# A change to a kernel

A Trainium2 kernel in raw Bass. Each change is traced through the code before it is run; then its result is given, and at the end why.

## The inputs

From the reference program:

~~~python
kernel_name = 'mk_seq_postln_d1_jaxref_r4_52b46f'
~~~

The reference program's inputs, by name, type and shape:

~~~text
L0_attn_x: float32 [4, 2048, 256]
L0_attn_Wq: float32 [256, 256]
L0_attn_bq: float32 [256]
L0_attn_Wk: float32 [256, 64]
L0_attn_bk: float32 [64]
L0_attn_Wv: float32 [256, 64]
L0_attn_bv: float32 [64]
L0_attn_Wo: float32 [256, 256]
L0_attn_bo: float32 [256]
L0_ffn_gate_w: float32 [32, 256]
L0_ffn_e_bias: float32 [32]
L0_ffn_up_w: float32 [32, 128, 256]
L0_ffn_down_w: float32 [32, 256, 128]
L0_ffn_shared_up_w: float32 [512, 256]
L0_ffn_shared_down_w: float32 [256, 512]
~~~

## The kernel

This version passes the check below. Parts that the changes do not touch are left out, as marked.

~~~python
import numpy as np
import concourse.bass as bass
from concourse import mybir
from concourse.alu_op_type import AluOpType as ALU
from contextlib import ExitStack
B, T, D = 4, 2048, 256
NH, NG, DH = 16, 4, 16
HPG = NH // NG
NE, FI, NSH = 32, 128, 512
NX = NE + NSH // FI
NGR, EPG, TOPG, TOPK = 8, 4, 4, 6
EPS = 1e-5
P = 128
C = D // P
NT = T // P
CH = 512
TPC = CH // P
NC = T // CH
QKV = D + 2 * NG * DH
QK = D + NG * DH
ROW = 64
M_ROW = 3 * DH
# ... lines 23 to 28 stand in the diff
    ACT = mybir.ActivationFunctionType
    AX = mybir.AxisListType
    ctx = ExitStack()
    with ctx:
        def sb(name, shape, dt, where=ctx):
            return where.enter_context(nc.sbuf_tensor(name, shape, dt))
        def pb(name, shape, dt, where):
            return where.enter_context(nc.psum_tensor(name, shape, dt))
        def sems(where, *names):
            return [where.enter_context(nc.semaphore(n)) for n in names]
        up_w = sb("up_w", [P, NX, C, 2, FI], f16)
        dn_w = sb("dn_w", [P, NX, 2 * D], f16)
        qkv_w = sb("qkv_w", [P, C, 2, QKV], f16)
        wo_w = sb("wo_w", [P, C, 2 * D], f16)
        gate_w = sb("gate_w", [P, C, 2, NE], f16)
        cos_t = sb("cos_t", [P, NT, DH], f32)
        sin_t = sb("sin_t", [P, NT, DH], f32)
        b_qkv = sb("b_qkv", [P, QKV], f32)
        b_o = sb("b_o", [P, D], f32)
        b_e = sb("b_e", [P, NE], f32)
        id32 = sb("id32", [P, P], f32)
        id16 = sb("id16", [P, P], f16)
        idb = sb("idb", [P, P], bf16)
        fut = sb("fut", [P, P], bf16)
        attn = sb("attn", [P, NT * D], f32)
        xhl = attn[:, :].bitcast(f16).rearrange("p (s c t) -> p s c t", s=2, c=C)
        def retire(names):
            numbers = [s.num for s in names]
            assert numbers == list(range(numbers[0], numbers[0] + len(numbers)))
            nc.all_engine_barrier(sems_to_clear=range(numbers[0], numbers[0] + len(numbers)))
        st = ExitStack()
        with st:
# ... lines 61 to 64 left out
            s_const, s_wup, s_wdn, s_small, s_whi, s_wlo = S = sems(
# ... lines 66 to 80 left out
            def _(sp):
                sp.dma_start(s_stage[:, qo:oo], wqkv).then_inc(s_small, 16)
                sp.dma_start(s_stage[:, oo:go], wo).then_inc(s_small, 16)
                sp.dma_start(s_stage[:, go:go + C * NE], gate).then_inc(s_small, 16)
                sp.dma_start(w_stage[:, 0:n_up], up).then_inc(s_wup, 16)
                sp.dma_start(w_stage[:, n_up:2 * n_up], down).then_inc(s_wdn, 16)
                for dst, src in consts:
                    sp.dma_start(dst, src).then_inc(s_const, 16)
                sp.wait_ge(s_const, 16 * len(consts))
            @block.scalar
            def _(act):
                for s, src, scale, hi, _lo in splits:
                    act.wait_ge(s, 48 if s is s_small else 16)
                    nc.scalar.activation(hi, src, ACT.Copy, scale=scale).then_inc(s_whi, 1)
            @block.vector
            def _(dve):
                for n, (s, src, scale, hi, lo) in enumerate(splits):
                    dve.wait_ge(s_whi, n + 1)
                    nc.vector.scalar_tensor_tensor(out=lo, in0=src, scalar=scale, in1=hi,
                                                   op0=ALU.mult, op1=ALU.subtract).then_inc(s_wlo, 1)
                dve.wait_ge(s_wlo, len(splits))
            del block
            nblk = S
        retire(nblk)
        with nc.Fori(0, B) as b:
            qkv_ctx = ExitStack()
# ... lines 107 to 116 stand in the diff
                x1t = sb("x1t", [P, 2, C, T], f16, ffn_ctx)
                ct = sb("ct", [P, T], f16, ffn_ctx)
                sel_w = sb("sel_w", [P, NX, P], f16, ffn_ctx)
                route(nc, sb, pb, sems, retire, b, x, select, sel_w, attn, wo_w, b_o, gate_w, b_e, id32, id16, x1, x1t, ct)
                with nc.Fori(0, NC) as n:
                    experts(nc, sb, pb, sems, retire, b, n, up_w, dn_w, sel_w, x1, x1t, ct, out)
def w_v(ap, width):
    return ap.rearrange("p (c n) -> p c n", n=width)
def project(nc, sb, pb, sems, retire, b, xt, xhl, qkv_w, b_qkv, cos_t, sin_t, id16, qs, ks, vs):
    f32, f16 = mybir.dt.float32, mybir.dt.float16
    ACT = mybir.ActivationFunctionType
    ph = ExitStack()
    with ph:
        xs = [sb(f"xs{n}", [P, C, CH], f32, ph) for n in range(2)]
        qkv = [sb(f"qkv{n}", [P, QKV], f32, ph) for n in range(2)]
        rc = [sb(f"rc{n}", [P, QK], f32, ph) for n in range(2)]
        rs = [sb(f"rs{n}", [P, QK], f32, ph) for n in range(2)]
        rot = [sb(f"rot{n}", [P, QK], f32, ph) for n in range(2)]
        qt = [sb(f"qt{n}", [P, NH * ROW], f16, ph) for n in range(2)]
        kt = [sb(f"kt{n}", [P, NG * 2 * P], f16, ph) for n in range(2)]
# ... lines 137 to 149 stand in the diff
            return qt[n][:, :].rearrange("p (h r) -> p h r", r=ROW)
        def k_rows(n, par, at):
            return kt[n][:, :].rearrange("p (g c) -> p g c", g=NG)[:, :, par * (P + ROW) + at:par * (P + ROW) + at + DH]
        ph2 = ExitStack()
        with ph2:
            block = ph2.enter_context(nc.Block())
            @block.sync
            def _(sp):
                for c in range(NC):
                    if c >= 2:
                        sp.wait_ge(s_xlo, c - 1)
                    sp.dma_start(xs[c % 2][:, :, :], xt[bass.ds(b, 1), :, :, c * CH:(c + 1) * CH].rearrange("o p c t -> p (o c) t")
                                 ).then_inc(s_x[c % 2], 16)
            @block.tensor
            def _(pe):
                for s in range(NT + 2):
                    if s < NT:
                        i = s
                        pe.wait_ge(s_xlo, i // TPC + 1)
                        if i >= 2:
                            pe.wait_ge(s_qkv, i - 1)
                        n = 0
                        for c in range(C):
                            for xp, wp in ((0, 0), (0, 1), (1, 0)):
                                mm = nc.tensor.matmul(pj[i % 2][:, 0:QKV], xhl[:, xp, c, i * P:(i + 1) * P], qkv_w[:, c, wp, :],
                                                      start=(n == 0), stop=(n == 3 * C - 1))
                                n += 1
                        mm.then_inc(s_proj, 1)
                    if s >= 2:
                        i = s - 2
                        pe.wait_ge(s_lo, 2 * i + 2 * 1)
                        if i >= 2:
                            pe.wait_ge(s_tqe, i - 1)
                            pe.wait_ge(s_tke, i - 1)
                        for j in range(8):
                            nc.tensor.transpose(tq[i % 2][:, j * P:(j + 1) * P], qt[i % 2][:, j * P:(j + 1) * P], id16[:, :])
                        for j in range(8):
                            mm = nc.tensor.transpose(tk[i % 2][:, j * P:(j + 1) * P], kt[i % 2][:, j * P:(j + 1) * P], id16[:, :])
                        mm.then_inc(s_tr, 1)
            @block.gpsimd
            def _(pool):
                for n in range(2):
                    nc.gpsimd.memset(qt[n][:, :].bitcast(f32), 0.0)
                    nc.gpsimd.memset(kt[n][:, :].bitcast(f32), 0.0).then_inc(s_set, 1)
                pool.wait_ge(s_set, 2)
                for n in range(2):
                    for par in range(2):
# ... lines 197 to 203 stand in the diff
                        pool.wait_ge(s_rot, i - 1)
                    for o in range(2):
                        src = qkv[i % 2][:, 0:QK].rearrange("p (h d e) -> p h d e", e=2, d=DH // 2)[:, :, :, 1 - o]
                        dst = rs[i % 2][:, :].rearrange("p (h d e) -> p h d e", e=2, d=DH // 2)[:, :, :, o]
                        sn = sin_t[:, i:i + 1, :].rearrange("p o (d e) -> p o d e", e=2)[:, :, :, o].to_broadcast([P, NH + NG, DH // 2])
                        nc.gpsimd.tensor_tensor(dst, src, sn, ALU.mult).then_inc(s_rs, 1)
            @block.scalar
            def _(act):
                def split(c):
                    act.wait_ge(s_x[c % 2], 16 * (c // 2 + 1))
                    nc.scalar.activation(xhl[:, 0, :, c * CH:(c + 1) * CH], xs[c % 2][:, :, :], ACT.Copy).then_inc(s_xhi, 1)
                split(0)
                act.wait_ge(s_set, 6)
                for s in range(1, NT + 4):
                    if s % TPC == 2 and s // TPC + 1 < NC:
                        split(s // TPC + 1)
# ... lines 220 to 226 stand in the diff
                        qh = heads(rot[i % 2][:, 0:D])
                        kh = heads(rot[i % 2][:, D:QK])
                        nc.scalar.activation(q_rows(i % 2)[:, :, 0:DH], qh, ACT.Copy).then_inc(s_hi, 1)
                        nc.scalar.activation(q_rows(i % 2)[:, :, DH:2 * DH], qh, ACT.Copy).then_inc(s_hi, 1)
                        for par in range(2):
                            nc.scalar.activation(k_rows(i % 2, par, 0), kh, ACT.Copy).then_inc(s_hi, 1)
                            nc.scalar.activation(k_rows(i % 2, par, 2 * DH), kh, ACT.Copy).then_inc(s_hi, 1)
                    if s >= 4:
                        i = s - 4
                        act.wait_ge(s_tr, i + 1)
                        nc.scalar.activation(ksv[:, :, i * P:(i + 1) * P], tk[i % 2][:, :].rearrange("p (j t) -> p j t", t=P),
                                             ACT.Copy).then_inc(s_tke, 1)
            @block.vector
            def _(dve):
                def split(c):
                    dve.wait_ge(s_xhi, c + 1)
                    nc.vector.tensor_tensor(xhl[:, 1, :, c * CH:(c + 1) * CH], xs[c % 2][:, :, :],
                                            xhl[:, 0, :, c * CH:(c + 1) * CH], ALU.subtract).then_inc(s_xlo, 1)
                split(0)
                for s in range(NT + 4):
                    if s % TPC == 2 and s // TPC + 1 < NC:
                        split(s // TPC + 1)
                    if s < NT:
                        i = s
                        dve.wait_ge(s_proj, i + 1)
                        if i >= 2:
                            dve.wait_ge(s_v, i - 1)
                            dve.wait_ge(s_rs, 2 * (i - 1))
                        nc.vector.tensor_tensor(qkv[i % 2][:, :], pj[i % 2][:, 0:QKV], b_qkv[:, :], ALU.add).then_inc(s_qkv, 1)
                        dve.wait_ge(s_qkv, i + 1)
                        if i >= 2:
                            dve.wait_ge(s_rot, i - 1)
                        cs = cos_t[:, i:i + 1, :].to_broadcast([P, NH + NG, DH])
                        nc.vector.tensor_tensor(heads(rc[i % 2][:, :]), heads(qkv[i % 2][:, 0:QK]), cs, ALU.mult).then_inc(s_rc, 1)
                    if 1 <= s <= NT:
                        i = s - 1
                        dve.wait_ge(s_rs, 2 * (i + 1))
                        dve.wait_ge(s_rc, i + 1)
                        if i >= 2:
                            dve.wait_ge(s_hi, 6 * (i - 1))
                            dve.wait_ge(s_lo, 2 * (i - 1))
                        nc.vector.tensor_tensor(rot[i % 2][:, :], rc[i % 2][:, :], rs[i % 2][:, :], ALU.add).then_inc(s_rot, 1)
                    if 2 <= s < NT + 2:
                        i = s - 2
                        dve.wait_ge(s_hi, 6 * (i + 1))
                        nc.vector.tensor_tensor(q_rows(i % 2)[:, :, 2 * DH:3 * DH], heads(rot[i % 2][:, 0:D]),
                                                q_rows(i % 2)[:, :, 0:DH], ALU.subtract).then_inc(s_lo, 1)
                        kr = kt[i % 2][:, :].rearrange("p (g c) -> p g c", g=NG)
                        klo = bass.AP(kr.tensor, kr.offset + DH, [kr.ap[0], [2 * P, NG], [P + ROW, 2], [1, DH]])
                        khi = bass.AP(kr.tensor, kr.offset, [kr.ap[0], [2 * P, NG], [P + ROW, 2], [1, DH]])
                        kh = rot[i % 2][:, D:QK].rearrange("p (g o d) -> p g o d", g=NG, o=1).to_broadcast([P, NG, 2, DH])
                        nc.vector.tensor_tensor(klo, kh, khi, ALU.subtract).then_inc(s_lo, 1)
                    if s >= 4 - 1:
                        i = s - 3
                        if i < NT:
                            dve.wait_ge(s_tr, i + 1)
# ... lines 283 to 519 stand in the diff
    dve.wait_ge(s_st, n + 1)
    nc.vector.bn_aggr(mv, st).then_inc(s_mv, 1)
    dve.wait_ge(s_sd, n + 1)
    nc.vector.reciprocal(rstd, sd).then_inc(s_rs, 1)
    dve.wait_ge(s_rs, n + 1)
def route(nc, sb, pb, sems, retire, b, x, select, sel_w, attn, wo_w, b_o, gate_w, b_e, id32, id16, x1, x1t, ct):
    f32, f16 = mybir.dt.float32, mybir.dt.float16
    ACT = mybir.ActivationFunctionType
    AX = mybir.AxisListType
    ph = ExitStack()
    with ph:
        xin = sb("xin", [P, NT, D], f32, ph)
        ah = [sb(f"ah{n}", [P, D], f16, ph) for n in range(2)]
        al = [sb(f"al{n}", [P, D], f16, ph) for n in range(2)]
        y0 = [sb(f"y0{n}", [P, D], f32, ph) for n in range(2)]
# ... lines 535 to 560 left out
        (s_x, s_xb, s_at, s_ah, s_al, s_w, s_y0, s_y1, s_st, s_mv, s_sd, s_eps, s_rs, s_n, s_xt, s_xh, s_xl, s_lg, s_sig, s_r, s_c0, s_ct, s_cte, s_sel) = S = sems(
# ... lines 562 to 565 left out
        with ph2:
            block = ph2.enter_context(nc.Block())
            @block.sync
            def _(sp):
                sp.dma_start(xin[:, :, :], x[bass.ds(b, 1), :, :].rearrange("o (i p) c -> p (o i) c", p=P)).then_inc(s_x, 16)
                sp.dma_start(sel_w[:, :, :], select).then_inc(s_sel, 16)
                sp.wait_ge(s_sel, 16)
            @block.gpsimd
            def _(pool):
# ... lines 575 to 582 left out
            def _(pe):
                for s in range(NT + 4):
                    if s < NT:
# ... lines 586 to 588 left out
                        for c in range(C):
                            mm = nc.tensor.transpose(ap_[i % 2][:, c * P:(c + 1) * P], attn[:, i * D + c * P:i * D + (c + 1) * P], id32[:, :])
                        mm.then_inc(s_at, 1)
                    if 1 <= s <= NT:
# ... lines 593 to 598 left out
                        for c in range(C):
                            mm = nc.tensor.matmul(wp_[i % 2][:, 0:D], al[i % 2][:, c * P:(c + 1) * P], wo_w[:, c, 0:D],
                                                  start=False, stop=(c == C - 1))
                        mm.then_inc(s_w, 1)
                    if 3 <= s < NT + 3:
# ... lines 604 to 607 left out
                        for c in range(C):
                            mm = nc.tensor.transpose(xp_[i % 2][:, c * P:(c + 1) * P], x1[:, i * D + c * P:i * D + (c + 1) * P], id32[:, :])
                        mm.then_inc(s_xt, 1)
                    if s >= 4:
# ... lines 612 to 614 left out
                        for c in range(C):
                            for xh, wh in ((0, 0), (0, 1), (1, 0)):
                                mm = nc.tensor.matmul(lg[:, i * NE:(i + 1) * NE], x1t[:, xh, c, i * P:(i + 1) * P], gate_w[:, c, wh, :],
                                                      start=(n == 0), stop=(n == 3 * C - 1))
                                n += 1
                        mm.then_inc(s_lg, 1)
                for half in range(2):
# ... lines 622 to 624 left out
                    for n in range(8):
                        mm = nc.tensor.transpose(cp[:, n * P:(n + 1) * P], cst[:, half * 8 + n, :], id16[:, :])
                    mm.then_inc(s_lg, 1)
            @block.scalar
            def _(act):
                for s in range(NT + 4):
                    if s < NT:
# ... lines 632 to 635 left out
                        nc.scalar.activation(ah[i % 2][:, :], ap_[i % 2][:, 0:D], ACT.Copy).then_inc(s_ah, 1)
                    if 2 <= s < NT + 2:
# ... lines 638 to 641 left out
                        if i >= 2:
                            act.wait_ge(s_rs, i - 1)
                        nc.scalar.activation(sd[i % 2][:, :], mv[i % 2][:, 1:2], ACT.Sqrt, bias=eps[:, :]).then_inc(s_sd, 1)
                    if 3 <= s < NT + 3:
                        i = s - 3
                        act.wait_ge(s_xt, i + 1)
                        nc.scalar.activation(x1t[:, 0, :, i * P:(i + 1) * P], xp_[i % 2][:, 0:D].rearrange("p (c t) -> p c t", c=C),
                                             ACT.Copy).then_inc(s_xh, 1)
# ... lines 650 to 656 left out
            def _(dve):
# ... lines 658 to 682 left out
                done = [0]
# ... lines 684 to 732 left out
def experts(nc, sb, pb, sems, retire, b, n, up_w, dn_w, sel_w, x1, x1t, ct, out):
    f32, f16 = mybir.dt.float32, mybir.dt.float16
    ACT = mybir.ActivationFunctionType
    NB = 3
    ph = ExitStack()
    with ph:
# ... lines 739 to 755 left out
        (s_z, s_r, s_r2, s_cb, s_h, s_hi, s_lo, s_dn, s_t0, s_t1, s_t2, s_st, s_mv, s_sd, s_eps, s_rs, s_n, s_out) = S = sems(
            ph, "e_z", "e_r", "e_r2", "e_cb", "e_h", "e_hi", "e_lo", "e_dn", "e_t0", "e_t1", "e_t2", "e_st", "e_mv", "e_sd", "e_epsd", "e_rs",
            "e_n", "e_out")
# ... lines 759 to 763 left out
        with ph2:
            block = ph2.enter_context(nc.Block())
            @block.tensor
            def _(pe):
                for s in range(NX + 2):
                    if s < NX:
# ... lines 770 to 773 left out
                        for c in range(C):
                            for xh, wh in ((0, 0), (1, 0), (0, 1)):
                                mm = nc.tensor.matmul(z[e % 2][:, :], up_w[:, e, c, wh, :], x1t[:, xh, c, cols],
                                                      start=(k == 0), stop=(k == 3 * C - 1))
                                k += 1
                        mm.then_inc(s_z, 1)
# ... lines 780 to 782 left out
                    if s >= 2:
                        e = s - 2
                        pe.wait_ge(s_lo, e + 1)
                        for k in range(TPC):
                            nc.tensor.matmul(o[k][:, :], hh[e % NB][:, k * P:(k + 1) * P], dn_w[:, e, :], start=(e == 0), stop=False)
                            mm = nc.tensor.matmul(o[k][:, 0:D], hl[e % NB][:, k * P:(k + 1) * P], dn_w[:, e, 0:D],
                                                  start=False, stop=(e == NX - 1))
                        mm.then_inc(s_dn, 1)
            @block.scalar
            def _(act):
                for s in range(NX + 1):
# ... lines 794 to 799 left out
                    if s >= 1:
# ... lines 801 to 804 left out
                        nc.scalar.activation(hh[e % NB][:, :], h[e % NB][:, :], ACT.Copy).then_inc(s_hi, 1)
                act.wait_ge(s_dn, NX)
                for k in range(TPC):
                    nc.scalar.activation(t0[k][:, :], o[k][:, D:2 * D], ACT.Copy, scale=un).then_inc(s_t0, 1)
                act.wait_ge(s_eps, 1)
                for k in range(TPC):
                    act.wait_ge(s_mv, k + 1)
                    if k >= 2:
                        act.wait_ge(s_rs, k - 1)
                    nc.scalar.activation(sd[k % 2][:, :], mv[k % 2][:, 1:2], ACT.Sqrt, bias=eps[:, :]).then_inc(s_sd, 1)
            @block.gpsimd
            def _(pool):
                nc.gpsimd.memset(eps[:, :], EPS).then_inc(s_eps, 1)
                for e in range(NX):
# ... lines 819 to 821 left out
                    nc.gpsimd.tensor_tensor(r2[e % NB][:, :], r[e % NB][:, :], r[e % NB][:, :], ALU.mult).then_inc(s_r2, 1)
            @block.vector
            def _(dve):
                for s in range(NX + 1):
                    if s < NX:
# ... lines 827 to 829 left out
                        if e >= NB:
                            dve.wait_ge(s_lo, e - NB + 1)
                        nc.vector.tensor_tensor(h[e % NB][:, :], r2[e % NB][:, :], cb[e % 2][:, :], ALU.mult).then_inc(s_h, 1)
                    if s >= 1:
                        e = s - 1
                        dve.wait_ge(s_hi, e + 1)
                        if e >= NB:
                            dve.wait_ge(s_dn, e - NB + 1)
                        nc.vector.tensor_tensor(hl[e % NB][:, :], h[e % NB][:, :], hh[e % NB][:, :], ALU.subtract).then_inc(s_lo, 1)
                for k in range(TPC):
# ... lines 840 to 842 left out
                    nc.vector.scalar_tensor_tensor(out=t1[k % 2][:, :], in0=o[k][:, 0:D], scalar=un, in1=t0[k][:, :],
                                                   op0=ALU.mult, op1=ALU.add).then_inc(s_t1, 1)
# ... lines 845 to 847 left out
                    nc.vector.tensor_tensor(t2[k % 2][:, :], t1[k % 2][:, :], x1[:, bass.ds(n * (TPC * D) + k * D, D)], ALU.add).then_inc(s_t2, 1)
                    dve.wait_ge(s_t2, k + 1)
                    norm_steps(nc, dve, t2[k % 2][:, :], st[k % 2][:, :], mv[k % 2][:, :], sd[k % 2][:, :], rstd[k % 2][:, :], s_st, s_mv, s_sd, s_rs, k)
                    nc.vector.tensor_scalar(yo[:, k, :], t2[k % 2][:, :], mv[k % 2][:, 0:1], rstd[k % 2][:, :],
                                            ALU.subtract, ALU.mult).then_inc(s_n, 1)
            @block.sync
            def _(sp):
                for k in range(TPC):
                    sp.wait_ge(s_n, k + 1)
                    sp.dma_start(outv[:, bass.ds(b * NT + n * TPC + k, 1), :], yo[:, k:k + 1, :]).then_inc(s_out, 16)
                sp.wait_ge(s_out, 16 * TPC)
        retire(S)
def kernel(**inputs):
# ... lines 861 to 864 left out
    def rows(w):
        return w.reshape(C, P, -1).transpose(1, 0, 2)
# ... lines 867 to 870 left out
    arrays = {
        "x": a["attn_x"],
        "xt": a["attn_x"].reshape(B, T, C, P).transpose(0, 3, 2, 1),
        "wqkv": rows(np.concatenate([a["attn_Wq"], a["attn_Wk"], a["attn_Wv"]], axis=1)),
        "bqkv": every(np.concatenate([a["attn_bq"], a["attn_bk"], a["attn_bv"]])),
        "wo": rows(a["attn_Wo"]),
        "bo": every(a["attn_bo"]),
        "gate": rows(a["ffn_gate_w"].T),
# ... lines 879 to 882 left out
    pos = np.arange(T, dtype=np.float32)[:, None]
    freq = np.exp(-(np.arange(0, DH, 2, dtype=np.float32) / DH) * np.log(np.float32(10000.0)))
    angle = pos * freq
    cos = np.repeat(np.cos(angle), 2, axis=1)
    sin = np.stack([-np.sin(angle), np.sin(angle)], axis=-1).reshape(T, DH)
    tiles = lambda t: t.reshape(NT, P, DH).transpose(1, 0, 2).astype(np.float32)
    select = np.zeros((P, NX, P), np.float16)
    for e in range(NX):
        select[e, e] = select[NX + e, e] = 1.0
    arrays |= {
        "rope_cos": tiles(cos), "rope_sin": tiles(sin),
        "eye32": np.eye(P, dtype=np.float32), "eye16": np.eye(P, dtype=np.float16), "eyeb": np.eye(P, dtype=ml_dtypes.bfloat16),
        "future": np.where(np.arange(P)[None, :] > np.arange(P)[:, None], -1e30, 0.0).astype(ml_dtypes.bfloat16),
        "select": select,
    }
    nc = _bacc.Bacc("TRN2", target_bir_lowering=False, num_devices=1)
    aps = {}
    for name, v in arrays.items():
        arrays[name] = v = np.ascontiguousarray(v)
        aps[name] = nc.dram_tensor(name, v.shape, mybir.dt.from_np(v.dtype), kind="ExternalInput").ap()
    aps["out"] = nc.dram_tensor("out", (B, T, D), mybir.dt.float32, kind="ExternalOutput").ap()
    layer(nc, **aps)
    return _run(nc, [arrays], core_ids=[0]).results[0]["out"]
~~~

## The check

Each version is built for the chip and then run in the instruction-level simulator with its race detector on. The run must end, and the outputs must be finite and agree with the reference within bounds. A version can fail by a data race, a semaphore race, a deadlock, NaN or inf, wrong values, a read of memory that it has not written, or a refusal by the build. The simulator fills memory that was never written with NaN and refuses most reads of bytes that still belong to an earlier tile. The race detector takes semaphore waits and drains, with what follows from them, as order. Queue order serves between TensorE's matmuls and transposes, except in the row-tile case below; on another engine it does not order a compute instruction's write after an earlier compute instruction's read, whatever the distance. It also counts as data races, when nothing orders them, two engines on one PSUM bank and 32-partition quadrant, reads included; two matmuls from different row tiles of one tiling mode into one bank and quadrant; and two Pool instructions in which different Q7 cores both read or both write the same 16 partitions, the cores being counted from each operand's start partition. A wait on an engine's compute instruction covers its earlier compute instructions. Most reads of SBUF or PSUM bytes last written under another tensor's name are refused, padding included.

## Change 1, to the kernel above

~~~diff
--- before.py
+++ after.py
@@ -23,6 +23,7 @@
 M_ONE = 64.0
 W_UP, W_DN, W_GATE, H_SCALE = 64.0, 64.0, 16.0, 16.0
 BIG = 3.0e38
+AHEAD = (32, 56, 104, 160)
 def layer(nc, x, xt, wqkv, bqkv, wo, bo, gate, ebias, up, down, rope_cos, rope_sin,
           eye32, eye16, eyeb, future, select, out):
     f32, f16, bf16 = mybir.dt.float32, mybir.dt.float16, mybir.dt.bfloat16
@@ -107,10 +108,9 @@
             with qkv_ctx:
                 qs = sb("qs", [P, (NH // 2) * T], f16, qkv_ctx)
                 ks = sb("ks", [P, 2 * NG * T], f16, qkv_ctx)
-                vs = sb("vs", [P, NT, NG * 32], f32, qkv_ctx)
+                vs = sb("vs", [P, NT, NG * DH], f32, qkv_ctx)
                 project(nc, sb, pb, sems, retire, b, xt, xhl, qkv_w, b_qkv, cos_t, sin_t, id16, qs, ks, vs)
-                with nc.Fori(0, NG) as g:
-                    attend(nc, sb, pb, sems, retire, g, qs, ks, vs, attn, id32, id16, idb, fut)
+                attend(nc, sb, pb, sems, retire, qs, ks, vs, attn, id32, id16, idb, fut)
             ffn_ctx = ExitStack()
             with ffn_ctx:
                 x1 = sb("x1", [P, NT * D], f32, ffn_ctx)
@@ -137,13 +137,12 @@
         pj = [pb(f"pj{n}", [P, 512], f32, ph) for n in range(2)]
         tq = [pb(f"tq{n}", [P, 1024], f16, ph) for n in range(2)]
         tk = [pb(f"tk{n}", [P, 1024], f16, ph) for n in range(2)]
-        (s_x0, s_x1, s_xhi, s_xlo, s_proj, s_qkv, s_rc, s_rs, s_rot, s_hi, s_v, s_lo, s_tr, s_tqe, s_tke, s_one, s_set) = S = sems(
+        (s_x0, s_x1, s_xhi, s_xlo, s_proj, s_qkv, s_rc, s_rs, s_rot, s_hi, s_v, s_lo, s_tr, s_tqe, s_tke, s_set) = S = sems(
             ph, "p_x0", "p_x1", "p_xhi", "p_xlo", "p_proj", "p_qkv", "p_rc", "p_rs", "p_rot", "p_hi", "p_v", "p_lo",
-            "p_tr", "p_tqe", "p_tke", "p_one", "p_set")
+            "p_tr", "p_tqe", "p_tke", "p_set")
         s_x = [s_x0, s_x1]
         qsv = qs[:, :].rearrange("p (j t) -> p j t", t=T)
         ksv = ks[:, :].rearrange("p (j t) -> p j t", t=T)
-        vsv = vs[:, :, :].rearrange("p i (g c) -> p i g c", c=32)
         def heads(ap):
             return ap.rearrange("p (h d) -> p h d", d=DH)
         def q_rows(n):
@@ -197,7 +196,6 @@
                         at = par * (P + ROW) + M_ROW
                         ones = kt[n][:, :].rearrange("p (g c) -> p g c", g=NG)[:, :, at:at + 2]
                         nc.gpsimd.memset(ones, M_ONE).then_inc(s_set, 1)
-                nc.gpsimd.memset(vsv[:, :, :, DH:32], 1.0).then_inc(s_one, 1)
                 for i in range(NT):
                     pool.wait_ge(s_qkv, i + 1)
                     if i >= 2:
@@ -220,7 +218,7 @@
                     if s - 1 < NT:
                         i = s - 1
                         act.wait_ge(s_qkv, i + 1)
-                        nc.scalar.activation(vsv[:, i, :, 0:DH], heads(qkv[i % 2][:, QK:QKV]), ACT.Copy).then_inc(s_v, 1)
+                        nc.scalar.activation(vs[:, i, :], qkv[i % 2][:, QK:QKV], ACT.Copy).then_inc(s_v, 1)
                         act.wait_ge(s_rot, i + 1)
                         if i >= 2:
                             act.wait_ge(s_tr, i - 1)
@@ -283,237 +281,260 @@
                             nc.vector.tensor_copy(qsv[:, :, i * P:(i + 1) * P],
                                                   tq[i % 2][:, :].rearrange("p (j t) -> p j t", t=P)).then_inc(s_tqe, 1)
         retire(S)
-def attend(nc, sb, pb, sems, retire, g, qs, ks, vs, attn, id32, id16, idb, fut):
+def attend(nc, sb, pb, sems, retire, qs, ks, vs, attn, id32, id16, idb, fut):
     f32, f16 = mybir.dt.float32, mybir.dt.float16
     ACT = mybir.ActivationFunctionType
     AX = mybir.AxisListType
-    NP = 3
-    units, blocks = [], []
+    NP, NSC = 4, 4
+    units, done = [], []
     for J in range(NC):
-        u = []
         for tt in range(TPC):
             width = (J * TPC + tt + 1) * P
-            pieces = [(0, min(width, 1024))] + ([(1024, width - 1024)] if width > 1024 else [])
             for h in range(HPG):
-                for n, (c0, w) in enumerate(pieces):
-                    u.append((tt, h, n, c0, w, n == len(pieces) - 1))
-        units.append(u)
-        blocks.append(TPC * (J + 1))
-    def share(J, j):
-        if J + 1 >= NC:
-            return []
-        steps = max(1, blocks[J] - 2)
-        u = units[J + 1]
-        return u[len(u) * min(j, steps) // steps:len(u) * min(j + 1, steps) // steps]
+                for n in range(-(-width // CH)):
+                    w = min(CH, width - n * CH)
+                    units.append((J, tt, h, n, n * CH, w, n * CH + w == width))
+        done.append(len(units))
+    NU = len(units)
+    steps = [(J, j) for J in range(NC) for j in range(TPC * (J + 1))]
+    NK = len(steps)
+    at_start = [AHEAD[0], AHEAD[1], AHEAD[2], AHEAD[3], NU + AHEAD[0]]
+    assert all(at_start[J] >= done[J] for J in range(NC))
+    def unit_plan():
+        plan = []
+        for k, (J, j) in enumerate(steps):
+            a, z, n = at_start[J], at_start[J + 1], TPC * (J + 1)
+            lo, hi = a + (z - a) * j // n, a + (z - a) * (j + 1) // n
+            plan.append((list(range(lo, hi)), [c for c in range(2 * NC) if lo < done[c % NC] + NU * (c // NC) <= hi]))
+        return plan
+    plan = unit_plan()
+    first = at_start[0]
+    first_rows = [c for c in range(NC) if done[c] <= first]
+    n_first = len(first_rows)
+    assert sum(len(u) for u, _ in plan) == NU
     ph = ExitStack()
     with ph:
         pt = [sb(f"pt{n}", [P, HPG, CH], f32, ph) for n in range(NP)]
         vg = sb("vg", [P, NT, 32], f32, ph)
-        mxp = [sb(f"mxp{n}", [P, 2, TPC * HPG], f32, ph) for n in range(2)]
+        mxp = [sb(f"mxp{n}", [P, NC, TPC * HPG], f32, ph) for n in range(2)]
         mrow = [sb(f"mrow{n}", [P, TPC * HPG, 2], f16, ph) for n in range(2)]
+        mcol = [sb(f"mcol{n}", [P, TPC * HPG], f32, ph) for n in range(2)]
         mt = [sb(f"mt{n}", [2 * HPG, CH], f16, ph) for n in range(2)]
-        ot = [sb(f"ot{n}", [P, CH], f32, ph) for n in range(2)]
-        rec = [sb(f"rec{n}", [P, TPC, HPG], f32, ph) for n in range(2)]
-        mx = [pb(f"mx{n}", [P, 1024], f32, ph) for n in range(2)]
-        sc = [pb(f"sc{n}", [P, CH], f32, ph) for n in range(2)]
+        ot = sb("ot", [P, CH], f32, ph)
+        rec = sb("rec", [P, TPC, HPG], f32, ph)
+        mx = [pb(f"mx{n}", [P, CH], f32, ph) for n in range(2)]
+        sc = [pb(f"sc{n}", [P, CH], f32, ph) for n in range(NSC)]
         pv = pb("pv", [P, CH], f32, ph)
         misc = pb("misc", [P, 1024], f16, ph)
         misc32 = misc[:, :].bitcast(f32)
-        (s_mx, s_red, s_mrow, s_comb, s_mhi, s_mt, s_mte, s_m, s_sc, s_ex, s_msk, s_pv, s_oe, s_otr, s_on, s_rec, s_vg) = S = sems(
-            ph, "a_mx", "a_red", "a_mrow", "a_comb", "a_mhi", "a_mt", "a_mte", "a_m", "a_sc", "a_ex", "a_msk", "a_pv",
-            "a_oe", "a_otr", "a_on", "a_rec", "a_vg")
-        n_two = [0, 0, 1, 2]
+        (s_mx, s_red, s_comb, s_mhi, s_mrow, s_mt, s_mte, s_m, s_sc, s_ex, s_msk, s_pv, s_oe, s_otr, s_on, s_rec, s_vg, s_one) = S = sems(
+            ph, "a_mx", "a_red", "a_comb", "a_mhi", "a_mrow", "a_mt", "a_mte", "a_m", "a_sc", "a_ex", "a_msk", "a_pv",
+            "a_oe", "a_otr", "a_on", "a_rec", "a_vg", "a_one")
+        RED0, EX0, PV0 = len(mx), NSC, NP
         at = attn[:, :].rearrange("p (i c) -> p i c", c=D)
+        def buf(c):
+            return c % 2
         ph2 = ExitStack()
         with ph2:
             block = ph2.enter_context(nc.Block())
             @block.sync
             def _(sp):
-                for J in range(NC):
-                    sp.wait_ge(s_mte, J + 1)
+                def send(g, J, c):
+                    sp.wait_ge(s_mte, c + 1)
                     for par in range(2):
                         for q in range(2):
                             r = (par * 2 + q) * 2
-                            sp.dma_start(qs[ROW * par + M_ROW:ROW * par + M_ROW + 2, bass.ds(g * (2 * T) + q * T + J * CH, CH)],
+                            sp.dma_start(qs[ROW * par + M_ROW:ROW * par + M_ROW + 2, bass.ds(g * (2 * T) + (q * T + J * CH), CH)],
                                          mt[J % 2][r:r + 2, :]).then_inc(s_m, 16)
-                sp.wait_ge(s_m, 64 * NC)
+                with sp.Fori(0, NG) as g:
+                    for J in range(NC):
+                        send(g, J, g * NC + J)
+                sp.wait_ge(s_m, 64 * NC * NG)
             @block.tensor
             def _(pe):
-                n_mx, u_sc, n_pv, n_diag = [0], [0], [0], [0]
-                def maximum(J, unit):
-                    tt, h, _n, c0, w, last = unit
-                    k = n_mx[0]
-                    if k >= 2:
-                        pe.wait_ge(s_red, k - 1)
-                    lhsT = qs[:, bass.ds(g * (2 * T) + (h // 2) * T + (J * TPC + tt) * P, P)]
-                    for c in range(0, w, CH):
-                        cw = min(CH, w - c)
-                        diag = last and c + cw == w
-                        mm = nc.tensor.matmul(mx[k % 2][:, c:c + cw], lhsT,
-                                              ks[:, bass.ds(g * (2 * T) + (h % 2) * T + c0 + c, cw)], start=True, stop=not diag)
-                        if diag:
-                            mm = nc.tensor.matmul(mx[k % 2][:, w - P:w], idb[:, :], fut[:, :], start=False, stop=True)
+                def maximum(g, n):
+                    J, tt, h, _n, c0, w, last = units[n % NU]
+                    pe.wait_ge(s_red, g * NU + (n + 1))
+                    off = (n // NU) * 2 * T
+                    out = mx[n % 2]
+                    mm = nc.tensor.matmul(out[:, 0:w], qs[:, bass.ds(g * (2 * T) + (off + (h // 2) * T + (J * TPC + tt) * P), P)],
+                                          ks[:, bass.ds(g * (2 * T) + (off + (h % 2) * T + c0), w)], start=True, stop=not last)
+                    if last:
+                        mm = nc.tensor.matmul(out[:, w - P:w], idb[:, :], fut[:, :], start=False, stop=True)
                     mm.then_inc(s_mx, 1)
-                    n_mx[0] += 1
-                def maximum_rows(J):
-                    pe.wait_ge(s_mrow, J + 1)
-                    if J >= 1:
-                        pe.wait_ge(s_mte, J)
-                    if J >= 2:
-                        pe.wait_ge(s_on, J - 1)
+                def maximum_rows(g, c, n_out):
+                    pe.wait_ge(s_mrow, g * NC + (c + 1))
+                    pe.wait_ge(s_mte, g * NC + c)
+                    pe.wait_ge(s_on, g * NC + n_out)
                     for tt in range(TPC):
                         mm = nc.tensor.transpose(misc[0:2 * HPG, tt * P:(tt + 1) * P],
-                                                 mrow[J % 2][:, tt * HPG:(tt + 1) * HPG, :].rearrange("p a b -> p (a b)"), id16[:, :])
+                                                 mrow[buf(c)][:, tt * HPG:(tt + 1) * HPG, :].rearrange("p a b -> p (a b)"), id16[:, :])
                     mm.then_inc(s_mt, 1)
-                def scores(J, j, h):
+                def scores(g, k, h):
+                    J, j = steps[k]
                     r = max(0, j - TPC * J) * P
-                    u = u_sc[0]
-                    if u >= 2:
-                        pe.wait_ge(s_ex, u - 1)
-                    nc.tensor.matmul(sc[u % 2][:, 0:CH - r], ks[:, bass.ds(g * (2 * T) + (h % 2) * T + j * P, P)],
-                                     qs[:, bass.ds(g * (2 * T) + (h // 2) * T + J * CH + r, CH - r)],
+                    u = HPG * k + h
+                    pe.wait_ge(s_ex, g * (HPG * NK) + (u + 1))
+                    nc.tensor.matmul(sc[u % NSC][:, 0:CH - r], ks[:, bass.ds(g * (2 * T) + ((h % 2) * T + j * P), P)],
+                                     qs[:, bass.ds(g * (2 * T) + ((h // 2) * T + J * CH + r), CH - r)],
                                      start=True, stop=True).then_inc(s_sc, 1)
-                    u_sc[0] += 1
-                def values(J, j):
-                    k = n_pv[0]
+                def values(g, k):
+                    J, j = steps[k]
                     r = max(0, j - TPC * J) * P
                     if j >= TPC * J:
-                        n_diag[0] += 1
-                        pe.wait_ge(s_msk, n_diag[0])
+                        pe.wait_ge(s_msk, g * (NC * TPC) + (J * TPC + j - TPC * J + 1))
                     else:
-                        pe.wait_ge(s_ex, 4 * (k + 1))
-                    if j == 0 and J >= 1:
-                        pe.wait_ge(s_oe, J)
+                        pe.wait_ge(s_ex, g * (HPG * NK) + (EX0 + HPG * (k + 1)))
+                    if j == 0:
+                        pe.wait_ge(s_oe, g * NC + J)
                     for h in range(HPG):
                         mm = nc.tensor.matmul(pv[32 * h:32 * h + 32, r:CH], vg[:, j, :], pt[k % NP][:, h, r:CH],
-                                              start=(j == 0), stop=(j == blocks[J] - 1), tile_position=(0, 32 * h))
+                                              start=(j == 0), stop=(j == TPC * (J + 1) - 1), tile_position=(0, 32 * h))
                     mm.then_inc(s_pv, 1)
-                    n_pv[0] += 1
-                def outputs(J):
-                    pe.wait_ge(s_oe, J + 1)
-                    pe.wait_ge(s_mte, min(J + 2, NC))
-                    if J >= 1:
-                        pe.wait_ge(s_on, J)
+                def outputs(g, J, n_rows):
+                    pe.wait_ge(s_oe, g * NC + (J + 1))
+                    pe.wait_ge(s_mte, g * NC + n_rows)
+                    pe.wait_ge(s_on, g * NC + J)
                     for tt in range(TPC):
-                        mm = nc.tensor.transpose(misc32[:, tt * P:(tt + 1) * P], ot[J % 2][:, tt * P:(tt + 1) * P], id32[:, :])
+                        mm = nc.tensor.transpose(misc32[:, tt * P:(tt + 1) * P], ot[:, tt * P:(tt + 1) * P], id32[:, :])
                     mm.then_inc(s_otr, 1)
-                for unit in units[0]:
-                    maximum(0, unit)
-                maximum_rows(0)
-                pe.wait_ge(s_vg, 1)
-                before = None
-                for J in range(NC):
-                    pe.wait_ge(s_m, 64 * (J + 1))
-                    for j in range(blocks[J]):
-                        scores(J, j, 0)
-                        scores(J, j, 1)
-                        if before is not None:
-                            values(*before)
-                        before = (J, j)
-                        scores(J, j, 2)
-                        scores(J, j, 3)
-                        for unit in share(J, j):
-                            maximum(J + 1, unit)
-                        if j == blocks[J] - 2 and J + 1 < NC:
-                            maximum_rows(J + 1)
+                def group(g, more):
+                    rows, n_rows, n_out = [], n_first, 0
+                    for k, (J, j) in enumerate(steps):
+                        if j == 0:
+                            pe.wait_ge(s_m, g * (64 * NC) + 64 * (J + 1))
+                        if k == 0:
+                            pe.wait_ge(s_vg, g + 1)
+                        scores(g, k, 0)
+                        scores(g, k, 1)
+                        if k > 0:
+                            values(g, k - 1)
+                        scores(g, k, 2)
+                        scores(g, k, 3)
+                        for c in rows:
+                            maximum_rows(g, c, n_out)
+                            n_rows += 1
+                        us, rows = plan[k]
+                        if not more:
+                            us, rows = [n for n in us if n < NU], [c for c in rows if c < NC]
+                        for n in us:
+                            maximum(g, n)
                         if j == 1 and J >= 1:
-                            outputs(J - 1)
-                values(*before)
-                outputs(NC - 1)
+                            outputs(g, J - 1, n_rows)
+                            n_out += 1
+                    values(g, NK - 1)
+                    for c in rows:
+                        maximum_rows(g, c, n_out)
+                        n_rows += 1
+                    outputs(g, NC - 1, n_rows)
+                for n in range(first):
+                    maximum(0, n)
+                for c in first_rows:
+                    maximum_rows(0, c, 0)
+                with pe.Fori(0, NG - 1) as g:
+                    group(g, True)
+                group(NG - 1, False)
             @block.scalar
             def _(act):
-                k = 0
-                def rows_out(J):
-                    act.wait_ge(s_mt, J + 1)
-                    if J >= 2:
-                        act.wait_ge(s_m, 64 * (J - 1))
-                    nc.scalar.activation(mt[J % 2][:, :], misc[0:2 * HPG, 0:CH], ACT.Copy).then_inc(s_mte, 1)
-                def output_out(J, k):
-                    act.wait_ge(s_pv, k)
-                    if J >= 2:
-                        act.wait_ge(s_otr, J - 1)
-                    nc.scalar.activation(ot[J % 2][:, :], pv[:, :], ACT.Copy).then_inc(s_oe, 1)
-                rows_out(0)
-                for J in range(NC):
-                    for j in range(blocks[J]):
+                def rows_out(g, c):
+                    act.wait_ge(s_mt, g * NC + (c + 1))
+                    if c >= 2:
+                        act.wait_ge(s_m, g * (64 * NC) + 64 * (c - 1))
+                    nc.scalar.activation(mt[buf(c)][:, :], misc[0:2 * HPG, 0:CH], ACT.Copy).then_inc(s_mte, 1)
+                def output_out(g, J):
+                    act.wait_ge(s_pv, g * NK + (PV0 + TPC * (J + 1) * (J + 2) // 2))
+                    act.wait_ge(s_otr, g * NC + J)
+                    nc.scalar.activation(ot[:, :], pv[:, :], ACT.Copy).then_inc(s_oe, 1)
+                def group(g, more):
+                    rows = []
+                    for k, (J, j) in enumerate(steps):
                         r = max(0, j - TPC * J) * P
-                        if k >= NP:
-                            act.wait_ge(s_pv, k - NP + 1)
+                        act.wait_ge(s_pv, g * NK + (k + 1))
                         for h in range(HPG):
-                            u = 4 * k + h
-                            act.wait_ge(s_sc, u + 1)
-                            nc.scalar.activation(pt[k % NP][:, h, r:CH], sc[u % 2][:, 0:CH - r], ACT.Exp,
+                            u = HPG * k + h
+                            act.wait_ge(s_sc, g * (HPG * NK) + (u + 1))
+                            nc.scalar.activation(pt[k % NP][:, h, r:CH], sc[u % NSC][:, 0:CH - r], ACT.Exp,
                                                  scale=DH ** -0.5).then_inc(s_ex, 1)
                             if h == 1 and j == 0 and J >= 1:
-                                output_out(J - 1, k)
-                        k += 1
-                        if j == blocks[J] - 2 and J + 1 < NC:
-                            rows_out(J + 1)
-                output_out(NC - 1, k)
+                                output_out(g, J - 1)
+                        for c in rows:
+                            rows_out(g, c)
+                        rows = [c for c in plan[k][1] if more or c < NC]
+                    for c in rows:
+                        rows_out(g, c)
+                    output_out(g, NC - 1)
+                act.sem_inc(s_ex, EX0)
+                for c in first_rows:
+                    rows_out(0, c)
+                with act.Fori(0, NG - 1) as g:
+                    group(g, True)
+                group(NG - 1, False)
             @block.gpsimd
             def _(pool):
-                vv = vs[:, :, :]
-                nc.gpsimd.tensor_copy(vg[:, :, :], vs[:, :, bass.ds(g * 32, 32)]).then_inc(s_vg, 1)
-                k = 0
-                for J in range(NC):
-                    for j in range(blocks[J]):
+                nc.gpsimd.memset(vg[:, :, DH:32], 1.0).then_inc(s_one, 1)
+                with pool.Fori(0, NG) as g:
+                    pool.wait_ge(s_pv, g * NK + PV0)
+                    nc.gpsimd.tensor_copy(vg[:, :, 0:DH], vs[:, :, bass.ds(g * DH, DH)]).then_inc(s_vg, 1)
+                    for k, (J, j) in enumerate(steps):
                         if j >= TPC * J:
                             r = (j - TPC * J) * P
-                            pool.wait_ge(s_ex, 4 * (k + 1))
+                            pool.wait_ge(s_ex, g * (HPG * NK) + (EX0 + HPG * (k + 1)))
                             dg = pt[k % NP][:, :, r:r + P]
                             nc.gpsimd.affine_select(out=dg, in_=dg, compare_op=ALU.is_ge, fill=0.0, base=0,
                                                     pattern=[[0, HPG], [1, P]], channel_multiplier=-1).then_inc(s_msk, 1)
-                        k += 1
             @block.vector
             def _(dve):
-                n_red = [0]
-                def reduce(J, unit):
-                    tt, h, n, _c0, w, _last = unit
-                    k = n_red[0]
-                    dve.wait_ge(s_mx, k + 1)
-                    if J >= 2:
-                        dve.wait_ge(s_mrow, J - 1)
+                def reduce(g, n):
+                    J, tt, h, piece, _c0, w, _last = units[n % NU]
+                    c = J + NC * (n // NU)
+                    dve.wait_ge(s_mx, g * NU + (n + 1))
+                    if c >= 2:
+                        dve.wait_ge(s_mrow, g * NC + (c - 1))
                     col = tt * HPG + (h % 2) * 2 + h // 2
-                    nc.vector.reduce_max(mxp[J % 2][:, n, col:col + 1], mx[k % 2][:, 0:w], AX.X).then_inc(s_red, 1)
-                    n_red[0] += 1
-                def rows(J):
-                    dve.wait_ge(s_red, n_red[0])
-                    m = mxp[J % 2][:, 0, :]
-                    if len(units[J]) > TPC * HPG:
-                        c = len(units[J]) // HPG - TPC
-                        a = (TPC - c) * HPG
-                        nc.vector.tensor_tensor(mxp[J % 2][:, 0, a:], mxp[J % 2][:, 0, a:], mxp[J % 2][:, 1, a:],
-                                                ALU.max).then_inc(s_comb, 1)
-                        dve.wait_ge(s_comb, n_two[J])
-                    if J >= 2:
-                        dve.wait_ge(s_mt, J - 1)
-                    nc.vector.tensor_scalar(mrow[J % 2][:, :, 0], m, -1.0 / M_ONE, None, ALU.mult).then_inc(s_mhi, 1)
-                    dve.wait_ge(s_mhi, J + 1)
-                    nc.vector.scalar_tensor_tensor(out=mrow[J % 2][:, :, 1], in0=m, scalar=-1.0 / M_ONE, in1=mrow[J % 2][:, :, 0],
+                    nc.vector.reduce_max(mxp[J % 2][:, piece, col:col + 1], mx[n % 2][:, 0:w], AX.X).then_inc(s_red, 1)
+                def rows(g, c):
+                    J = c % NC
+                    dve.wait_ge(s_red, g * NU + (RED0 + NU * (c // NC) + done[J]))
+                    if c >= 2:
+                        dve.wait_ge(s_mrow, g * NC + (c - 1))
+                        dve.wait_ge(s_mt, g * NC + (c - 1))
+                    m = mcol[J % 2]
+                    nc.vector.reduce_max(m[:, :], mxp[J % 2][:, 0:J + 1, :].rearrange("p n c -> p c n"), AX.X).then_inc(s_comb, 1)
+                    dve.wait_ge(s_comb, g * NC + (c + 1))
+                    nc.vector.tensor_scalar(mrow[J % 2][:, :, 0], m[:, :], -1.0 / M_ONE, None, ALU.mult).then_inc(s_mhi, 1)
+                    dve.wait_ge(s_mhi, g * NC + (c + 1))
+                    nc.vector.scalar_tensor_tensor(out=mrow[J % 2][:, :, 1], in0=m[:, :], scalar=-1.0 / M_ONE, in1=mrow[J % 2][:, :, 0],
                                                    op0=ALU.mult, op1=ALU.subtract).then_inc(s_mrow, 1)
-                def divide(J):
-                    dve.wait_ge(s_otr, J + 1)
-                    if J >= 2:
-                        dve.wait_ge(s_on, J - 1)
+                def divide(g, J):
+                    dve.wait_ge(s_otr, g * NC + (J + 1))
+                    dve.wait_ge(s_on, g * NC + J)
                     o = misc32.rearrange("p (t h c) -> p t h c", h=HPG, c=32)
-                    nc.vector.reciprocal(rec[J % 2][:, :, :], o[:, :, :, DH]).then_inc(s_rec, 1)
-                    dve.wait_ge(s_rec, J + 1)
+                    nc.vector.reciprocal(rec[:, :, :], o[:, :, :, DH]).then_inc(s_rec, 1)
+                    dve.wait_ge(s_rec, g * NC + (J + 1))
                     dst = at[:, J * TPC:(J + 1) * TPC, bass.ds(g * (HPG * DH), HPG * DH)].rearrange("p t (h d) -> p t h d", d=DH)
                     nc.vector.tensor_tensor(dst, o[:, :, :, 0:DH],
-                                            rec[J % 2][:, :, :].rearrange("p t (h o) -> p t h o", o=1).to_broadcast([P, TPC, HPG, DH]),
+                                            rec[:, :, :].rearrange("p t (h o) -> p t h o", o=1).to_broadcast([P, TPC, HPG, DH]),
                                             ALU.mult).then_inc(s_on, 1)
-                for unit in units[0]:
-                    reduce(0, unit)
-                rows(0)
-                for J in range(NC):
-                    for j in range(blocks[J]):
-                        for unit in share(J, j):
-                            reduce(J + 1, unit)
-                        if j == blocks[J] - 2 and J + 1 < NC:
-                            rows(J + 1)
+                def group(g, more):
+                    for k, (J, j) in enumerate(steps):
+                        us, rs = plan[k]
+                        for n in us:
+                            if more or n < NU:
+                                reduce(g, n)
+                        for c in rs:
+                            if more or c < NC:
+                                rows(g, c)
                         if j == 1 and J >= 1:
-                            divide(J - 1)
-                divide(NC - 1)
+                            divide(g, J - 1)
+                    divide(g, NC - 1)
+                dve.sem_inc(s_red, RED0)
+                for n in range(first):
+                    reduce(0, n)
+                for c in first_rows:
+                    rows(0, c)
+                with dve.Fori(0, NG - 1) as g:
+                    group(g, True)
+                group(NG - 1, False)
         retire(S)
 def norm_steps(nc, dve, y, st, mv, sd, rstd, s_st, s_mv, s_sd, s_rs, n):
     nc.vector.bn_stats(st, y).then_inc(s_st, 1)
~~~

### Trace

1. Hunks in order.
 - Constants: `AHEAD = (32, 56, 104, 160)`.
 - `layer`: `vs` shrinks from `NG * 32` to `NG * DH` columns; the outer `nc.Fori` over groups goes, and `attend` is called once per batch.
 - `project`: `s_one`, `vsv` and the memset of ones go; the `s_v` copy writes `vs[:, i, :]`.
 - `attend`: units become pieces of at most 512 columns. `pt` has NP=4 buffers, `sc` NSC=4 banks, `mx` 2 one-bank tensors, `ot` and `rec` one each, `mcol` is new. Semaphores gain `a_one`. Offsets `RED0, EX0, PV0 = len(mx), NSC, NP` = 2, 4, 4. Loops over g sit inside each engine's program, with all waits as `g * count + offset`.

2. The plan. Width for (J, tt) is (4J+tt+1)·128, so it has J+1 pieces. Units per J are 16(J+1), giving done = 16, 48, 96, 160 and NU = 160. Steps: 4+8+12+16, so NK = 40. `at_start` is 32, 56, 104, 160, 192, so the assert holds (32≥16, 56≥48, 104≥96, 160≥160). The plan sums to 192−32 = 160 = NU, so the second assert holds. `first` = 32 and `first_rows` = [0]. Nothing refuses here.

3. PSUM: `mx` 2 banks, `sc` 4, `pv` 1, `misc` 1024 f16 = 2 KiB = 1. The total is 8 of 8, which fits.

4. SBUF, in bytes per partition. Resident: `up_w` 36864, `dn_w` 36864, `qkv_w` 3072, `wo_w` 2048, `gate_w` 256, `cos_t` and `sin_t` 2048, biases 1536+1024+128, `id32` 512, `id16`, `idb` and `fut` 768, `attn` 16384: 101504. Add `qs` 32768, `ks` 32768, `vs` 4096: 171136. In `attend`: `pt` 32768, `vg` 2048, `mxp` 512, `mrow` 128, `mcol` 128, `mt` 2048, `ot` 2048, `rec` 64: 39744. The total is 210880. The Trainium skill's SBUF page gives about 208 KiB usable, 212992. About 2112 bytes remain, so it fits, with a thin margin.

5. `vs` and `vg`. `nc.scalar.activation(vs[:, i, :], qkv[i % 2][:, QK:QKV], ACT.Copy)` writes 64 columns, all of `vs`. The pool copies `vs[:, :, bass.ds(g * DH, DH)]` into `vg[:, :, 0:DH]` and the memset fills columns 16 to 31 with 1.0. Does anything wait on `s_one`? No printed wait does, but PE's wait on `s_vg` is on a later Pool instruction, and a wait covers that engine's earlier ones. Both Pool writes give each core its own partitions. This closes, provided `s_vg` rises.

6. The running-maximum prologue. PE `maximum(0, 0)` does `pe.wait_ge(s_red, g * NU + (n + 1))`, that is 1. `dve.sem_inc(s_red, RED0)` puts 2 there before any reduction, so units 0 and 1 pass. Unit 2 waits for 3, which is 2 plus the reduction of unit 0. DVE's `reduce` waits `s_mx >= n+1`, which PE supplies. After 32 units `s_red` is 34. `rows(0, 0)` waits for 2+16 = 18, which is met. It then raises `s_comb`, `s_mhi` and `s_mrow` to 1. `maximum_rows(0, 0, 0)` waits `s_mrow>=1`, `s_mte>=0`, `s_on>=0`, and raises `s_mt` to 1. ACT's `rows_out(0, 0)` waits `s_mt>=1` and raises `s_mte`. SP's `send` waits `s_mte>=1`, and four DMAs bring `s_m` to 64. The prologue runs.

7. `s_ex` offset. `act.sem_inc(s_ex, EX0)` gives 4. `scores(0, 0, h)` waits for u+1 = 1 to 4, so four banks may be filled ahead. `values` and the pool use `EX0 + HPG * (k + 1)`. The count and offset agree.

8. `s_pv` offset. Which lines touch it?
 - Increment: `mm.then_inc(s_pv, 1)` in `values`, one per step.
 - Waits: ACT `act.wait_ge(s_pv, g * NK + (k + 1))`; ACT `output_out`, `PV0 + TPC * (J + 1) * (J + 2) // 2`; pool `pool.wait_ge(s_pv, g * NK + PV0)`.
 The pattern matches the other two: with 4 preloaded, step k needs k−3 completed values. Is 4 preloaded? ACT's program opens with `act.sem_inc(s_ex, EX0)` and DVE's with `dve.sem_inc(s_red, RED0)`. The pool program opens with the `s_one` memset and then the loop. PE opens with the `maximum` calls, and SP with its Fori. None adds PV0 to `s_pv`. The hunk prints the whole of `attend`, so no omitted line can do it.

9. Following `s_pv` = 0 through the first trip, g = 0.
 - Pool: after the memset it waits `s_pv >= 4`, ahead of the copy that raises `s_vg`.
 - PE in `group`, k = 0: passes `s_m >= 64`, then `pe.wait_ge(s_vg, g + 1)` needs 1, so it stops before the first score.
 - ACT: after `rows_out(0, 0)`, `act.wait_ge(s_pv, 1)` at k = 0 stops it before the first Exp.
 - The only increment of `s_pv` is in PE's `values(0, 0)`, behind the `s_vg` wait. PE waits on the pool and the pool waits on PE.
 Even without the pool's wait, ACT would wait for a value that needs `s_msk` 1, which needs `s_ex` 8, which needs that same ACT. The cycle holds twice over.

10. Could a previous life of `s_pv` supply the 4? `retire(S)` clears the range behind a barrier at the end of the phase, and on the first batch nothing has run `values` at all. The semaphore starts at 0. So the cycle is reached in batch 0.

11. Remaining places. The single `ot`: `output_out` waits `s_otr >= g * NC + J`, so the transposes of the former use are done. `misc` serves rows and outputs: `maximum_rows` waits `s_mte` for c and `s_on` for n_out, while `outputs` waits `s_mte` for n_rows and `s_on` for J, so each use is evacuated first. `mcol[J % 2]` is rewritten after `s_mrow >= c-1`, by the same engine's completed reader. The four `tile_position=(0, 32 * h)` matmuls are column tiles in distinct quadrants. None of these fails before the stop in step 9, since the prologue of step 6 touches only `mx`, `misc`, `mrow`, `mcol`, `mt` and `mxp`.

12. Could the prologue race first? `mx[n % 2]` is rewritten only after its reduction, by step 6. The `misc` transposes are read by ACT after `s_mt`. The DMAs write the `M_ROW` rows of `qs` for J=0 after `s_mte >= 1`, which follows `s_mrow`, itself after the reductions of units 0 to 15. Units 16 to 31 use query columns of J=1, from 512 on, so they do not meet the DMA's columns 0 to 511. No race precedes the stop.

13. Weighing: the build's asserts and space sums hold, and the prologue is ordered. The missing preload of `s_pv` is certain on every schedule: Pool, PE and ACT all stop in the first step of the first group. The forecast is a deadlock.

Verdict before the run: it deadlocks (chance of passing: 3 in 100).

### Result

The version deadlocked.

~~~text
DeadlockException: Deadlock detected!
simulate(): machine quiescent with 6 timeline(s) still parked — deadlock:
  Core 0: PL waits for PE, PE waits for PL.
  The program has branches, so an instruction said to be still to come may never run.
  Core 0: PL is stuck at I-14651 (FusedRegOps, just before kernel.py:477): a_pv (Sem133) is 0 and must be >= 4. PE I-1533 (Matmult, kernel.py:391) would add 1, but comes 53 instructions after I-13683, where PE is stuck; 79 more instructions would add to it.
  Core 0: PE is stuck at I-13683 (FusedRegOps, just before kernel.py:378): a_vg (Sem138) is 0 and must be >= 1. PL I-5298 (TensorCopy, kernel.py:477) would add 1, but comes 1 instruction after I-14651, where PL is stuck.
  Core 0: DVE is stuck at I-5456 (TensorReduce, kernel.py:494): a_mx (Sem122) is 32 and must be >= 33. PE I-1305 (Matmult, kernel.py:363) adds 1 on each pass of its loop, and PE is stuck in that loop at I-13683; 319 more instructions would add to it.
  Core 0: ACT is stuck at I-14647 (FusedRegOps, just before kernel.py:456): a_pv (Sem133) is 0 and must be >= 1. PE I-1533 (Matmult, kernel.py:391) would add 1, but comes 53 instructions after I-13683, where PE is stuck; 79 more instructions would add to it.
  Core 0: SP is stuck at I-13669 (FusedRegOps, just before kernel.py:347): a_mte (Sem128) is 1 and must be >= 2. ACT I-4088 (Activation, kernel.py:443) adds 1 on each pass of its loop, and ACT is stuck in that loop at I-14647; 7 more instructions would add to it.
~~~

## Trying a fix

Steps 8 and 9 found it: `a_pv` is 0 where PL needs 4 and ACT needs 1, and PE waits for PL's `a_vg`. A preload of `PV0` is owed; PE, which also raises `s_pv` later, gives it, like ACT for `s_ex`. DVE and SP stop downstream.

~~~diff
--- before.py
+++ after.py
@@ -428,4 +428,5 @@
                         n_rows += 1
                     outputs(g, NC - 1, n_rows)
+                pe.sem_inc(s_pv, PV0)
                 for n in range(first):
                     maximum(0, n)
~~~

With 4 preloaded, the pool's first wait passes, `s_vg` rises, and ACT at step k needs k-3 finished values, which frees `pt[k % NP]`. `output_out` for J = 0 needs 8, that is four values, and group g's copy needs all earlier groups' values. NK, NU and the unit counts keep the buffer parities between trips. The remaining risk is a race in the group loops that the stop hid; recounting the reuse of `mt`, `mrow`, `mcol` and `misc` shows none. Chance of passing: 88 in 100.

The patched version deadlocked.

~~~text
DeadlockException: Deadlock detected!
simulate(): machine quiescent with 7 timeline(s) still parked — deadlock:
  Core 0: ACT waits for PE, PE waits for SP, SP waits for ACT.
  The program has branches, so an instruction said to be still to come may never run.
  Core 0: ACT is stuck at I-4584 (Activation, kernel.py:457): a_sc (Sem130) is 96 and must be >= 97. PE I-1425 (Matmult, kernel.py:378) adds 1 on each pass of its loop, and PE is stuck in that loop at I-14343; 319 more instructions would add to it.
  Core 0: PE is stuck at I-14343 (FusedRegOps, just before kernel.py:378): a_m (Sem129) is 192 and must be >= 256. SP I-1183 (DMACopy, kernel.py:347) adds 16 on each pass of its loop, and SP is stuck in that loop at I-13678; 15 more instructions would add to it.
[cut]
~~~

### A second try, on top of the first

The first fault is gone: ACT has passed 24 steps. A second one, hidden behind it, shows. `a_sc` at 96 puts ACT at k = 24, step (3, 0). PE waits there for `a_m` 256, but only three sends, 192, are in. The fourth needs `rows_out` of c = 3. Its row falls where lo < 160 <= hi, and with `AHEAD[3]` = 160 = `done[3]` that is (2, 11), the last step of J = 2. PE and ACT serve `rows` one step later, behind the scores of (3, 0), which wait for that send. Rows 1 and 2 have 8 units of margin (56 against 48, 104 against 96) and fall one step earlier, as does row 4. A repair must bring row 3 to (2, 10) at the latest; the constant suffices, and the three engines keep one plan.

~~~diff
--- before.py
+++ after.py
@@ -24,5 +24,5 @@
 W_UP, W_DN, W_GATE, H_SCALE = 64.0, 64.0, 16.0, 16.0
 BIG = 3.0e38
-AHEAD = (32, 56, 104, 160)
+AHEAD = (32, 56, 104, 168)
 def layer(nc, x, xt, wqkv, bqkv, wo, bo, gate, ebias, up, down, rope_cos, rope_sin,
           eye32, eye16, eyeb, future, select, out):
~~~

J = 2 now spans 104 to 168, so step (2, 10) covers 157 to 162 and takes row 3, which is served at (2, 11) before the wait for 256. Row 4, at 176, falls at (3, 5). The plan still sums to 160. Eight units of the next group come earlier; their reductions into `mxp[0]` wait for row 2, long done, and need no later row. A race in later trips, not yet run, is the remaining risk. Chance of passing: 88 in 100.

The patched version passed the check.

The run confirms that the two edits together pass; it was not run on a chip. They cure both stops and add no wait. `AHEAD` was not tested alone. Two readings are false: "as does row 4", since that row fell at (3, 7), not the second-last step, and "must bring row 3 to (2, 10)", since PE could also serve the pending row before its wait for 256 at (3, 0), and ACT before its first Exp there. The first try's "The remaining risk is a race" was wrong as well: a second deadlock remained. In the second try, the eight units are only those that move into block 2; most of the next group's units in block 3 come earlier too.

## Why change 1 failed

The rule comes from the code: a wait needs an increment that does not lie behind it. Before the change no preload was owed: `if k >= NP` skipped the early waits, and the pool copied without waiting.

The second stop, which the first try's run shows, breaks the same rule. The rows that a query block needs have to be transposed by PE ahead of its wait for their send, and copied by ACT ahead of its wait for that block's first scores. The old kernel issued `maximum_rows(J + 1)` at `j == blocks[J] - 2`, inside block J. The new plan serves a row one step after the step that completes it, so a row completed in the last step of blocks 0 to 2 slips behind the next block's wait on `s_m`. The assert `at_start[J] >= done[J]` admits equality, which is that case. A strict inequality would not be enough: with 161 to 165 in place of 160, row 3 still falls at (2, 11). A chip would hang too.

The trace in hindsight. The forecast was right, and steps 8 and 9 decided it: no line adds `PV0`, and the pool, PE and ACT stop at exactly the waits that the message names. The message's `a_mx` 32, `a_mte` 1 and `a_pv` 0 confirm the prologue of step 6 and the zero start of step 10. One detail is false: step 11 says the prologue touches only the tensors it lists, but the DMAs of step 6 also write `qs`, as step 12 says; this does not bear on the stop. Step 9 is also loose where it calls `values(0, 0)` the only increment of `s_pv`: it is the first of one per step, and the others stand behind the same wait.

The review was incomplete, too. Step 2 recorded "160≥160" and closed on the assert without asking in which step the rows for J=3 are issued. The first try's run stopped there, and the patched version removes that second deadlock. The space sum, 210880 bytes, recounts correctly, and the patched version raises no space refusal.

To carry over. When loop guards such as `if k >= NP` are replaced by waits offset by a constant, find the preload for each such semaphore. When work is replanned across steps, check that each instruction that helps to produce a row is issued, on its own queue, before any wait there that depends on that row.
